# A change to a kernel

A Trainium2 kernel in raw Bass for eight cores. Each change is traced through the code before it is run; then its result is given, and at the end why.

## The inputs

From the reference program:

~~~python
kernel_name = 'mk_hybrid_d1_jaxref_1024_7cc195'
~~~

The reference program's inputs, by name, type and shape, before any split over the cores:

~~~text
L0_attn_a_x: float32 [8, 2048, 1024]
L0_attn_a_Wq: float32 [1024, 1024]
L0_attn_a_bq: float32 [1024]
L0_attn_a_Wk: float32 [1024, 1024]
L0_attn_a_bk: float32 [1024]
L0_attn_a_Wv: float32 [1024, 1024]
L0_attn_a_bv: float32 [1024]
L0_attn_b_Wq: float32 [1024, 1024]
L0_attn_b_Wk: float32 [1024, 1024]
L0_attn_b_Wv: float32 [1024, 1024]
L0_attn_b_gq: float32 [64]
L0_attn_b_gk: float32 [64]
L0_attn_b_Wo: float32 [1024, 1024]
L0_attn_b_bo: float32 [1024]
L0_attn_b_ln_w: float32 [1024]
L0_attn_b_ln_b: float32 [1024]
L0_ffn_Wg: float32 [1024, 8]
L0_ffn_A: float32 [8, 1024, 16]
L0_ffn_B: float32 [8, 16, 1024]
~~~

## The kernel

This version passes the check below. Parts that the changes do not touch are left out, as marked.

~~~python
from collections import namedtuple
import numpy as np
import concourse.bass as bass
import concourse.mybir as mybir
from concourse.bass_utils import run_bass_kernel_spmd
from concourse.ap import AP
F32 = mybir.dt.float32
BF16 = mybir.dt.bfloat16
AF = mybir.ActivationFunctionType
ALU = mybir.AluOpType
AX = mybir.AxisListType
D = 1024
DC = 8
H = 16
HP = 8
# ... lines 16 to 18 left out
T = 2048
TC = 16
# ... lines 21 to 24 left out
XS = 5
def Sems(nc, stage, names):
    return namedtuple(stage, names)(*[nc.alloc_semaphore(f"{stage}_{n}")
                                      for n in names.split()])
def build_core():
    nc = bass.Bass("TRN2", target_bir_lowering=False)
    dram = {"x": nc.dram_tensor("x", [T, D], F32, kind="ExternalInput")}
    for nm, shp in [("aWq", [D, D]), ("aWk", [D, D]), ("aWv", [D, D]),
                    ("abq", [D]), ("abk", [D]), ("abv", [D]),
                    ("bWq", [D, D]), ("bWk", [D, D]), ("bWv", [D, D]),
                    ("bWo", [D, D]), ("bgq", [HD]), ("bgk", [HD]),
                    ("bbo", [D]), ("blnw", [D]), ("blnb", [D]),
                    ("fWg", [D, NE]), ("fA", [NE, D, NR]), ("fB", [NE, NR, D])]:
        dram[nm] = nc.dram_tensor(nm, shp, F32, kind="ExternalInput")
# ... lines 39 to 44 stand in the diff
    ones_row = nc.alloc_sbuf_tensor([1, 512], BF16)
# ... lines 46 to 55 stand in the diff
    qkb = nc.alloc_sbuf_tensor([128, 2 * DC], F32)
    mhalf = nc.alloc_sbuf_tensor([128, 1], F32)
    mvB = nc.alloc_sbuf_tensor([128, 2 * TC], F32)
    mvC = nc.alloc_sbuf_tensor([128, 2 * TC], F32)
    mvD = nc.alloc_sbuf_tensor([128, 2 * TC], F32)
    veps = nc.alloc_sbuf_tensor([128, TC], F32)
    rsB = nc.alloc_sbuf_tensor([128, TC], F32)
    nmB = nc.alloc_sbuf_tensor([128, TC], F32)
# ... lines 64 to 71 left out
    nsum = nc.alloc_sbuf_tensor([128, 2], F32)
    sg8 = nc.alloc_sbuf_tensor([128, 2 * 8], F32)
    cw8 = nc.alloc_sbuf_tensor([128, 2 * 8], F32)
    AW = nc.alloc_sbuf_tensor([128, DC * AWN], BF16)
# ... lines 76 to 81 stand in the diff
    bqcol = nc.alloc_sbuf_tensor([128, DC], BF16)
    ntok = nc.alloc_sbuf_tensor([1, 1], BF16)
    st6 = nc.alloc_sbuf_tensor([128, 2 * 12], F32)
    scf1 = nc.alloc_sbuf_tensor([128, 1024], F32)
    scb1 = nc.alloc_sbuf_tensor([128, 1024], BF16)
    xt = nc.alloc_sbuf_tensor([128, XS * 1024], F32)
    brow = nc.alloc_sbuf_tensor([1, D], BF16)
    Wb0 = nc.alloc_sbuf_tensor([128, DC * 1024], BF16)
    fmA = nc.alloc_sbuf_tensor([128, DC * T], BF16)
    act2 = nc.alloc_sbuf_tensor([128, TC * 1024], BF16)
# ... lines 92 to 99 stand in the diff
    Qcirc = act3[:, 14336:16384]
    open_ = []
    def salloc(shape, dt_):
        g_ = nc.sbuf_tensor(shape, dt_)
        open_.append(g_)
        handle = g_.__enter__()
        return handle
# ... lines 107 to 110 left out
    bkrow = salloc([1, D], BF16)
    plrow = salloc([1, D], BF16)
    gch = salloc([128, 1024], BF16)
    rdb = salloc([128, 1024], BF16)
    sfree_all()
    xab = salloc([128, 2 * 1024], BF16)
    xaT = salloc([128, 2 * 1024], BF16)
# ... lines 118 to 130 stand in the diff
    usum = scf2[:, DC * TC:DC * TC + DC]
    bqcrow = scb1[0:1, 0:D]
    pA = nc.alloc_psum_tensor([128, 1024], F32)
    pB = nc.alloc_psum_tensor([128, 1024], F32)
    pP1 = nc.alloc_psum_tensor([128, 1024], F32)
    pP2 = nc.alloc_psum_tensor([128, 1024], F32)
    pAb = AP(pA.ap().tensor, 0, [[1024, 128], [1, 1024]]).bitcast(BF16)
    pBb = AP(pB.ap().tensor, 0, [[1024, 128], [1, 1024]]).bitcast(BF16)
    pTb = AP(pP2.ap().tensor, 0, [[1024, 128], [1, 1024]]).bitcast(BF16)
# ... lines 140 to 143 left out
    def psab(i):
        return pA if i % 2 == 0 else pB
    SROW = ((pA, 0), (pB, 0), (pP1, 0), (pP2, 0), (pA, 0), (pA, 512), (pB, 0), (pB, 512))
    def s_psum(r):
        ps, o = SROW[r]
# ... lines 149 to 166 left out
    def block_at(b):
        if b < 16:
            hp, q = b // 2, b % 2
# ... lines 170 to 175 stand in the diff
    def d_tp(k):
        return pTb[:, 1024:2048] if k < KIN else pEb[:, 0:1024]
    def d_h(k):
# ... lines 179 to 185 stand in the diff
    lnA = Sems(nc, "lnA", "ld0 ld1 ld2 ld3 ld4 st rt app mm ev us")
    sg = Sems(nc, "gramS", "row left ea ev")
    gp = Sems(nc, "gramP", "mm ev lmm lev")
    gh = Sems(nc, "gramH", "mm ea ev wr")
    sk = Sems(nc, "skew", "rd mm ea ev s3 circ")
    wq = Sems(nc, "wqT", "mm ea ev")
    mp = Sems(nc, "mproj", "mm ev bmm bev")
    lnA_ld = (lnA.ld0, lnA.ld1, lnA.ld2, lnA.ld3, lnA.ld4)
    ao = Sems(nc, "aout", "mm ev ld0 ld1 ld2 ld3 ld4")
    FFSEM = "st rt app tp xe hm gd gs hw tw we om oe"
# ... lines 196 to 202 stand in the diff
    ao_ld = (ao.ld0, ao.ld1, ao.ld2, ao.ld3, ao.ld4)
    ffB_st = (ffB.st0, ffB.st1, ffB.st2, ffB.st3, ffB.st4)
    ffD_ld = (ffD.ld0, ffD.ld1, ffD.ld2, ffD.ld3)
    ffD_st = (ffD.st0, ffD.st1, ffD.st2, ffD.st3)
    def xrow(k):
        return xt[:, 1024 * (k % XS):1024 * (k % XS) + 1024]
# ... lines 209 to 212 left out
    def half(buf, k, n=1024):
        return buf[:, n * (k % 2):n * (k % 2) + n]
    def pool_prog(g):
        n = 0
        def fence(instr):
            nonlocal n
            n += 1
            instr.then_inc(su.g, 1)
            g.wait_ge(su.g, n)
        ordered = 0
        def in_order(instr):
            nonlocal ordered
            ordered += 1
            instr.then_inc(su.pool, 1)
            g.wait_ge(su.pool, ordered)
        def wload(dst, name, sem):
# ... lines 229 to 235 left out
        def norm_root(st, rt, mv, rs_, nm_, k):
# ... lines 237 to 241 left out
            g.tensor_scalar(nm_[:, k:k + 1], mv[:, 2 * k:2 * k + 1], -1.0,
                            rs_[:, k:k + 1], ALU.mult, ALU.mult).then_inc(rt, 1)
# ... lines 244 to 249 left out
        g.affine_select(out=ident[:], in_=ident[:],
                        compare_op=ALU.not_equal, fill=1.0, base=0,
                        pattern=[[-1, 128]], channel_multiplier=1).then_inc(su.id, 1)
# ... lines 253 to 264 left out
        fence(g.iota(s0, pattern=[[-64, 2], [0, 64]], base=0,
                     channel_multiplier=1, allow_small_or_imprecise_dtypes=True))
        fence(g.tensor_scalar(s1, s0, 0.0, None, ALU.is_ge))
        fence(g.tensor_scalar(s2, s0, 64.0, None, ALU.is_lt))
        fence(g.tensor_tensor(E2rep[:], s1, s2, ALU.mult))
        fence(g.iota(s0[:, 0:2], pattern=[[-64, 2]], base=0,
                     channel_multiplier=1, allow_small_or_imprecise_dtypes=True))
# ... lines 272 to 277 stand in the diff
                    in_=dram["bgq"].ap()[:, None]).then_inc(su.gq1, 16)
        g.dma_start(out=gcol[0:64, 1:2],
                    in_=dram["bgk"].ap()[:, None]).then_inc(su.gk0, 16)
        g.dma_start(out=gcol[64:128, 1:2],
                    in_=dram["bgk"].ap()[:, None]).then_inc(su.gk1, 16)
        g.wait_ge(su.gq0, 16)
        g.wait_ge(su.gq1, 16)
        fence(g.tensor_scalar(gq2rep[:], E2rep[:], gcol[:, 0:1], None, ALU.mult))
# ... lines 286 to 296 stand in the diff
                    ).then_inc(wf.lw, 16)
        g.dma_start(out=lnbc[:], in_=AP(dram["blnb"], 0, [[1, 128], [128, DC]]),
                    allow_slow_non_contiguous=True
                    ).then_inc(wf.lb, 16)
        g.wait_ge(wf.lb, 16)
        g.tensor_copy(lnbh[:], lnbc[:]).then_inc(wf.bb, 1)
# ... lines 303 to 315 left out
        def double_norm_root(k):
            c0, c1 = slice(2 * k, 2 * k + 1), slice(2 * k + 1, 2 * k + 2)
            g.wait_ge(lnC.st, k + 1)
# ... lines 319 to 327 left out
            g.tensor_tensor(cfac[:, k:k + 1], swC[:, k:k + 1], r2C[:, c1], ALU.mult
                            ).then_inc(lnC.rt, 1)
        g.wait_ge(gh.mm, 1)
        g.wait_ge(wf.lw, 16)
        for it in range(TC + 1):
# ... lines 333 to 336 left out
            if it < TC:
                dc = it % DC
                dst = Wb1 if it < DC else Wb0
                g.wait_ge((wf.ld0, wf.ld1)[it % 2], 16 * (it // 2 + 1))
                g.tensor_scalar(dst[:, 1024 * dc:1024 * (dc + 1)], half(wst, it),
                                lnwc[:, dc:dc + 1], None, ALU.mult).then_inc(wf.fold, 1)
# ... lines 343 to 375 stand in the diff
                y.wait_ge(lnA.app, k - XS + 1)
            y.dma_start(out=xrow(k), in_=xrows(dram["x"], k)).then_inc(lnA_ld[k % XS], 16)
        y.wait_ge(gh.ea, 1)
        y.wait_ge(gh.ev, 1)
        for r in range(2):
            y.dma_start(out=AP(dskew, 1024 * r, [[2177, 128], [1, 1024]]),
                        in_=gch[:]).then_inc(gh.wr, 16)
        y.wait_ge(gh.wr, 32)
# ... lines 384 to 393 left out
        def load_x(k):
            if k >= XS:
                y.wait_ge(ffB_st[k % XS], 16 * (k // XS))
                y.wait_ge(lnC.app, k - XS + 1)
            else:
                y.wait_ge(lnA.app, TC)
            y.dma_start(out=xrow(k), in_=xrows(dram["x"], k)).then_inc(ao_ld[k % XS], 16)
        def load_w(i):
            if i >= 2:
                y.wait_ge(wf.fold, i - 1)
                y.wait_ge(wf.copy, i - 1)
            y.dma_start(out=half(wst, i),
                        in_=AP(dram["bWk" if i < DC else "bWq"], 128 * 1024 * (i % DC),
                               [[1024, 128], [1, 1024]])
                        ).then_inc((wf.ld0, wf.ld1)[i % 2], 16)
# ... lines 409 to 412 left out
        for it in range(TC + 3):
            if it >= 3:
                k = it - 3
                y.wait_ge(ffB.oe, k + 1)
                y.dma_start(out=xrows(dxb1, k), in_=xrow(k)).then_inc(ffB_st[k % XS], 16)
            if it + 2 < TC:
                load_w(it + 2)
            if XS <= it + 2 < TC:
                load_x(it + 2)
        def load_x1(k):
            if k == TC - 1:
                y.wait_ge(at.av, 32 * TC)
# ... lines 425 to 439 stand in the diff
                load_x1(k + 3)
            if k == 10:
                load_x1(TC - 1)
# ... lines 443 to 445 left out
    def tensor_prog(t):
        def norm_tp(app, k, buf, done, ps):
            t.wait_ge(app, k + 1)
# ... lines 449 to 463 left out
        def ffn_tw(ff, k, ps):
            t.wait_ge(ff.hw, k + 1)
            t.transpose(ps, half(hwb, k, 128), ident[:]).then_inc(ff.tw, 1)
# ... lines 467 to 469 left out
        def ffn_o(ff, k):
            t.wait_ge(ff.we, k + 1)
            if k >= 1:
                t.wait_ge(ff.oe, k)
            ffn_o_mm(k, pP1[:, 0:512], 0)
            ffn_o_mm(k, pP1[:, 512:1024], 1).then_inc(ff.om, 1)
# ... lines 476 to 484 left out
        t.wait_ge(su.id, 1)
        for k in range(TC):
            t.wait_ge(lnA.app, k + 1)
# ... lines 488 to 554 left out
        t.wait_ge(su.v, 1)
# ... lines 556 to 562 left out
        mm.then_inc(gp.lmm, 1)
        t.wait_ge(wl.aWk, 16)
        for j in range(DC):
            t.wait_ge(gp.ev, j + 1)
# ... lines 567 to 574 left out
        t.wait_ge(gp.lev, 1)
# ... lines 576 to 584 left out
        for g_ in range(DC):
            if g_ >= 4:
                t.wait_ge(wq.ev if g_ % 2 else wq.ea, (g_ - 4) // 2 + 1)
            for i in range(DC):
                mm = t.transpose(wq_psum(g_)[:, 128 * i:128 * (i + 1)],
# ... lines 590 to 598 stand in the diff
        t.matmul(pP1[0:1, 0:512], ones_col[:], rdb[:, 0:512], start=True, stop=True)
        t.matmul(pP1[0:1, 512:1024], ones_col[:], rdb[:, 512:1024],
# ... lines 601 to 607 stand in the diff
            for a in range(DC):
                mm = t.matmul(pP2[0:1, 512 * nn:512 * (nn + 1)], bqcol[:, a:a + 1],
                              Qcirc[:, 128 * a + 512 * nn:128 * a + 512 * (nn + 1)],
# ... lines 611 to 622 left out
        def aout(k):
            if k >= 1:
                t.wait_ge(ao.ev, k)
# ... lines 626 to 638 left out
            mm.then_inc(ao.mm, 1)
        def v_proj(k, nn):
            if k >= 1:
                t.wait_ge(bv.ev, 2 * (k - 1) + nn + 1)
            if nn == 0:
                t.wait_ge(lnC.ev, k + 1)
# ... lines 645 to 649 left out
            mm.then_inc(bv.mm, 1)
        def bias_cols(i):
            t.wait_ge(wf.copy, i + 1)
            t.wait_ge(ffB.we, i + 1)
            dc = i % DC
            ws = half(wub, i)
            for ec in range(DC):
# ... lines 657 to 662 stand in the diff
        t.wait_ge(wl.bWv, 16)
        t.wait_ge(wf.bb, 1)
        for it in range(TC + 3):
            if 1 <= it <= TC:
                if it >= 3:
                    t.wait_ge(lnC.ev, it - 2)
                norm_tp(ffB.app, it - 1, xab, ffB.tp, pTb)
            if it < TC:
                aout(it)
            if 1 <= it <= TC:
                if it >= 2:
                    t.wait_ge(wf.acc, it - 1)
# ... lines 675 to 680 stand in the diff
            if 1 <= it <= TC:
                ffn_tw(ffB, it - 1, pW)
            if it >= 3:
                v_proj(it - 3, 1)
# ... lines 685 to 764 stand in the diff
                                   T * hp + 128 * sc:T * hp + 128 * (sc + 1)],
                              act2[64 * a:64 * a + 64, q0:q0 + 512],
                              start=True, stop=True)
            mm.then_inc(at.al, 1)
        def key_sums(i):
            b, sc = i // TC, i % TC
            hp, _ = block_at(b)
            if sc == 0 and b >= 2:
                t.wait_ge(at.ev, b - 1)
            for a in range(2):
                mm = t.matmul(pP1[64 * a:64 * a + 64, 512 * (b % 2):512 * (b % 2) + 512],
                              act1[:, 1024 * sc + 128 * hp + 64 * a:
                                   1024 * sc + 128 * hp + 64 * (a + 1)],
                              RB[:, 1024 * (i % 4) + 512 * a:
                                 1024 * (i % 4) + 512 * (a + 1)],
                              start=(sc == 0), stop=(sc == TC - 1))
# ... lines 781 to 787 stand in the diff
            if b > 16 + KIN:
                t.wait_ge(ffD.oe, 2 * KIN)
            t.matmul(pP2[:, 512:1024], gq2rep[:], act2[:, q0:q0 + 512],
                     start=True, stop=True).then_inc(at.gm, 1)
        def wo_mm(f, j, ps):
            tc, nn = f // 2, f % 2
            if j < HP:
                return t.matmul(ps, colT[:, T * j + 128 * tc:T * j + 128 * (tc + 1)],
                                Wb1[:, 1024 * j + 512 * nn:1024 * j + 512 * (nn + 1)],
# ... lines 797 to 817 stand in the diff
            if w < KIN and sc in (3, 8):
                f = 2 * w + (sc == 8)
                t.wait_ge(wo.ev, f)
# ... lines 821 to 826 stand in the diff
                if sc == 3 and w == 8:
                    t.wait_ge(at.ev, 24)
            if w < KIN and sc in WO_STEPS:
                for j in WO_STEPS[sc]:
                    mm = wo_mm(2 * w + (sc >= 8), j, pP2[:, 0:512])
                    if j == HP:
                        mm.then_inc(wo.mm, 1)
            if 0 <= k < KIN:
                if sc == 2:
                    if k >= 1:
                        t.wait_ge(ffD.oe, 2 * k)
                    t.wait_ge(at.ge, b)
# ... lines 839 to 849 left out
                elif sc == 13:
                    t.wait_ge(ffD.we, k + 1)
                    t.wait_ge(wo.ev, 2 * min(w + 1, KIN))
                    ffn_o_mm(k, pP2[:, 0:512], 0).then_inc(ffD.om, 1)
                elif sc == 14:
                    t.wait_ge(at.ge, b + 1)
                    ffn_o_mm(k, pP2[:, 512:1024], 1).then_inc(ffD.om, 1)
        def wo_tile(w):
            for f in (2 * w, 2 * w + 1):
# ... lines 859 to 863 left out
                wo_mm(f, HP, ps).then_inc(wo.mm, 1)
# ... lines 865 to 868 left out
        def tail_h(k):
            if k > KIN:
                t.wait_ge(ffD.we, k)
            ffn_h(ffD, k, d_h(k))
        def tail_o(k):
            t.wait_ge(ffD.we, k + 1)
            t.wait_ge(ffD.oe, 2 * k)
            for nn in range(2):
                ffn_o_mm(k, pP2[:, 512 * nn:512 * (nn + 1)], nn).then_inc(ffD.om, 1)
        t.wait_ge(at.sg, 32 * TC)
        t.wait_ge(at.ev, 32)
        t.wait_ge(at.ge, 32)
# ... lines 881 to 895 left out
    def vector_prog(v):
# ... lines 897 to 912 left out
        def gate_apply(ff, k, ps):
# ... lines 914 to 921 left out
            v.tensor_tensor(half(hwb, k, 128).rearrange("p (e r) -> p e r", e=NE),
                            ps[:, 0:NE * NR].rearrange("p (e r) -> p e r", e=NE),
                            cwv, ALU.mult).then_inc(ff.hw, 1)
        def gate_tp(ff, k, ps, out_per_tile):
# ... lines 926 to 928 left out
            v.tensor_copy(half(hwT, k, 128), ps).then_inc(ff.we, 1)
        def ffn_add(ff, k, xv):
            v.wait_ge(ff.om, k + 1)
            v.tensor_tensor(xv, pP1[:], xv, ALU.add).then_inc(ff.oe, 1)
        def evict(dst, ps, mm, n, ev):
            v.wait_ge(mm, n)
            v.tensor_copy(dst, ps).then_inc(ev, 1)
        for k in range(TC + 2):
            if k < TC:
                v.wait_ge(lnA_ld[k % XS], 16 * (k // XS + 1))
# ... lines 939 to 944 left out
        v.drain()
        v.tensor_reduce(usum, AP(ured.tensor, ured.offset,
                                 [ured.ap[0], [1, DC], [DC, TC]]), AX.X, ALU.add)
        v.drain()
# ... lines 949 to 955 left out
        def p_evict(j):
            v.wait_ge(gp.mm, j + 1)
            v.scalar_tensor_tensor(prow(j), bvb[:], usum[:, j:j + 1], psab(j)[:],
                                   ALU.mult, ALU.add).then_inc(gp.ev, 1)
# ... lines 960 to 969 left out
        l_evict(6)
        for j in range(2, DC):
            p_evict(j)
# ... lines 973 to 981 stand in the diff
                xv = xrow(it)
                v.wait_ge(ao.mm, it + 1)
                v.wait_ge(ao_ld[it % XS], 16 * (it // XS + 1))
                v.tensor_tensor(xv, pA[:], xv, ALU.add).then_inc(ao.ev, 1)
            if it >= 1:
                gate_top(ffB, it - 1, pH)
            if it < TC:
                v.drain()
                row_stats(xrow(it), mvB, it, ffB.st)
            if it >= 1:
# ... lines 992 to 994 left out
                qv = qkb[:, DC * (i // DC):DC * (i // DC) + DC]
                v.wait_ge(wf.mm, i + 1)
                if i % DC == 0:
                    v.tensor_copy(qv, pCol).then_inc(wf.acc, 1)
                else:
                    v.tensor_tensor(qv, pCol, qv, ALU.add).then_inc(wf.acc, 1)
# ... lines 1001 to 1030 stand in the diff
            v.wait_ge(wo.mm, f + 1)
            if nn == 0:
                v.wait_ge(ffD_ld[xdslot(w)], 16 * (w // 3 + 1) if w < TC - 1 else 16)
            xv = xdrow(w)[:, 512 * nn:512 * (nn + 1)]
            v.tensor_tensor(xv, ps, xv, ALU.add).then_inc(wo.ev, 1)
        def d_apply(k):
            v.wait_ge(ffD.rt, k + 1)
            if k >= 2:
                v.wait_ge(ffD.tp, k - 1)
            v.tensor_scalar(half(xab, k), xdrow(k), mvD[:, 2 * k:2 * k + 1],
                            rsD[:, k:k + 1], ALU.subtract, ALU.mult).then_inc(ffD.app, 1)
        def d_tp_copy(k):
# ... lines 1043 to 1045 left out
            v.tensor_copy(half(xaT, k), d_tp(k)).then_inc(ffD.xe, 1)
        def d_add(k, nn):
            xv = xdrow(k)[:, 512 * nn:512 * (nn + 1)]
            v.wait_ge(ffD.om, 2 * k + nn + 1)
            v.tensor_tensor(xv, pP2[:, 512 * nn:512 * (nn + 1)], xv, ALU.add
                            ).then_inc(ffD.oe, 1)
        def gated_sums(b):
            _, o = block_at(b)
            v.wait_ge(at.av, TC * (b + 1))
            v.drain()
# ... lines 1056 to 1064 stand in the diff
                gated_sums(b - 1)
            if 0 <= k < KIN:
                d_tp_copy(k)
# ... lines 1068 to 1073 stand in the diff
            v.wait_ge(at.gm, b + 1)
            v.tensor_copy(gqs, pP2[:, 512:1024]).then_inc(at.ge, 1)
            if 0 <= w < KIN:
                wo_add(2 * w + 1)
                v.drain()
# ... lines 1079 to 1086 left out
        def tile_stats(w):
            v.drain()
# ... lines 1089 to 1108 left out
    def scalar_prog(s):
        def row_apply(ff_rt, k, xv, buf, free, rs_, nm_, app):
# ... lines 1111 to 1113 left out
            s.activation(half(buf, k), xv, AF.Identity, bias=nm_, scale=rs_
                         ).then_inc(app, 1)
        def row_tp(ff, k, ps):
# ... lines 1117 to 1119 left out
            s.activation(half(xaT, k), ps, AF.Copy).then_inc(ff.xe, 1)
        def gate_sig(ff, k, ps):
            s.wait_ge(ff.gd, k + 1)
            s.activation(half(sg8, k, 8), ps[:, NE * NR:AWN], AF.Sigmoid,
                         bias=nsum[:, k % 2:k % 2 + 1], scale=2.0).then_inc(ff.gs, 1)
        for k in range(TC + 1):
            if k < TC:
                s.wait_ge(lnA.rt, k + 1)
                s.activation(act1[:, 1024 * k:1024 * (k + 1)], xrow(k), AF.Identity,
                             bias=nmB[:, k:k + 1], scale=rsB[:, k:k + 1]
# ... lines 1130 to 1144 left out
        def evict(dst, ps, mm, n, ev):
            s.wait_ge(mm, n)
            s.activation(dst, ps, AF.Copy).then_inc(ev, 1)
# ... lines 1148 to 1162 left out
        def v_evict(k, nn):
            s.wait_ge(bv.mm, 2 * k + nn + 1)
            s.activation(act1[:, 1024 * k + 512 * nn:1024 * k + 512 * (nn + 1)],
                         pB[:, 512 * nn:512 * (nn + 1)], AF.Copy,
                         scale=cfac[:, k:k + 1]).then_inc(bv.ev, 1)
        for it in range(TC + 3):
# ... lines 1169 to 1178 left out
            if 2 <= it <= TC + 1:
                k = it - 2
                s.wait_ge(lnC.mm, k + 1)
                s.activation(AP(fmA.ap().tensor, 128 * k,
                                [[DC * T, 128], [T, 8], [1, 128]]),
                             pTb[:, 0:1024].rearrange("p (j q) -> p j q", j=8),
                             AF.Copy).then_inc(lnC.ev, 1)
            if it < TC:
                row_apply(ffB.rt, it, xrow(it), xab, ffB.tp, rsB[:, it:it + 1],
                          nmB[:, it:it + 1], ffB.app)
# ... lines 1189 to 1216 stand in the diff
        for i in range(32 * TC):
            s.wait_ge(at.al, i + 1)
            if i >= 4:
                s.wait_ge(at.av, i - 3)
            s.activation(RB[:, 1024 * (i % 4):1024 * (i % 4) + 1024], psab(i)[:],
                         AF.Sigmoid, bias=-THRESH * SHARP, scale=SHARP
                         ).then_inc(at.sg, 1)
            b, sc = i // TC, i % TC
# ... lines 1225 to 1235 left out
    with nc.Block() as block:
        @block.tensor
        def _(t):
            tensor_prog(t)
        @block.vector
        def _(v):
            vector_prog(v)
        @block.scalar
        def _(s):
            scalar_prog(s)
        @block.gpsimd
        def _(g):
            pool_prog(g)
        @block.sync
        def _(y):
# ... lines 1251 to 1262 left out
def kernel(**inputs):
    B = inputs["L0_attn_a_x"].shape[0]
# ... lines 1265 to 1276 left out
~~~

## The check

Each version is built for the chip and then run in the instruction-level simulator with its race detector on. The run must end, and the outputs must be finite and agree with the reference within bounds. A version can fail by a data race, a semaphore race, a deadlock, NaN or inf, wrong values, a read of memory that it has not written, or a refusal by the build. The simulator fills memory that was never written with NaN and refuses most reads of bytes that still belong to an earlier tile. The race detector takes semaphore waits and drains, with what follows from them, as order. Queue order serves between TensorE's matmuls and transposes, except in the row-tile case below; on another engine it does not order a compute instruction's write after an earlier compute instruction's read, whatever the distance. It also counts as data races, when nothing orders them, two engines on one PSUM bank and 32-partition quadrant, reads included; two matmuls from different row tiles of one tiling mode into one bank and quadrant; and two Pool instructions in which different Q7 cores both read or both write the same 16 partitions, the cores being counted from each operand's start partition. A wait on an engine's compute instruction covers its earlier compute instructions. Most reads of SBUF or PSUM bytes last written under another tensor's name are refused, padding included.

## Change 1, to the kernel above

~~~diff
--- before.py
+++ after.py
@@ -39,6 +39,7 @@
     dy = nc.dram_tensor("y", [T, D], F32, kind="ExternalOutput")
     dskew = nc.dram_tensor("skew", [128 * 2177], BF16, kind="Internal")
     ds3 = nc.dram_tensor("s3", [3 * D], BF16, kind="Internal")
+    drn = nc.dram_tensor("rn", [24 * 4096], F32, kind="Internal")
     dxb1 = nc.dram_tensor("xb1", [T, D], F32, kind="Internal")
     def xrows(dt_, tc):
         return dt_.ap()[128 * tc:128 * (tc + 1), :]
@@ -46,10 +47,7 @@
     ones_col = nc.alloc_sbuf_tensor([128, 1], BF16)
     ident = nc.alloc_sbuf_tensor([128, 128], BF16)
     E2rep = nc.alloc_sbuf_tensor([128, 128], BF16)
-    E4 = nc.alloc_sbuf_tensor([128, 128], BF16)
-    Z4 = nc.alloc_sbuf_tensor([128, 128], BF16)
-    Ebc = nc.alloc_sbuf_tensor([128, 128], BF16)
-    nlo = nc.alloc_sbuf_tensor([128, 1], F32)
+    identf = nc.alloc_sbuf_tensor([128, 128], F32)
     lnwc = nc.alloc_sbuf_tensor([128, DC], F32)
     lnbc = nc.alloc_sbuf_tensor([128, DC], F32)
     lnbh = nc.alloc_sbuf_tensor([128, DC], BF16)
@@ -76,6 +74,11 @@
     B_all = nc.alloc_sbuf_tensor([128, D], BF16)
     gq2rep = nc.alloc_sbuf_tensor([128, 128], BF16)
     E2C = nc.alloc_sbuf_tensor([128, 2], F32)
+    E2b = nc.alloc_sbuf_tensor([128, 2], BF16)
+    rr = nc.alloc_sbuf_tensor([128, 2 * 32], F32)
+    graw = nc.alloc_sbuf_tensor([128, 32], F32)
+    gat = nc.alloc_sbuf_tensor([128, 32], F32)
+    rT = nc.alloc_sbuf_tensor([32, 2 * 128], F32)
     gk2 = nc.alloc_sbuf_tensor([128, 2], BF16)
     gcol = nc.alloc_sbuf_tensor([128, 2], F32)
     usumb = nc.alloc_sbuf_tensor([128, DC], BF16)
@@ -92,8 +95,9 @@
     Wb1 = nc.alloc_sbuf_tensor([128, DC * 1024], BF16)
     act1 = nc.alloc_sbuf_tensor([128, TC * 1024], BF16)
     act3 = nc.alloc_sbuf_tensor([128, TC * 1024], BF16)
-    colT = fmA
+    colT = act2
     RB = AP(xt.ap().tensor, 0, [[XS * 1024, 128], [1, 2048]]).bitcast(BF16)
+    Rb = xt[:, 2048:5120]
     wst = AP(act3.ap().tensor, 8192, [[TC * 1024, 128], [1, 4096]]).bitcast(F32)
     xnb = AP(scf1.ap().tensor, 0, [[1024, 128], [1, 1024]]).bitcast(BF16)
     wub = act3[:, 12288:14336]
@@ -118,13 +122,8 @@
     hwb = salloc([128, 2 * 128], BF16)
     hwT = salloc([128, 2 * 128], BF16)
     sfree_all()
-    sqb = salloc([128, 2 * 2048], BF16)
-    hlb = salloc([128, 512], BF16)
-    gat = salloc([128, 2 * 32], F32)
-    ssb = scf1[:, 0:512]
-    hib = xnb[:, 1024:1536]
-    tmb = xnb[:, 1536:2048]
-    gqs = ssb
+    sqb = salloc([128, 8 * 512], BF16)
+    gqs = scf1[:, 0:512]
     bvb = scf1
     scf2 = AP(scb1.ap().tensor, 0, [[1024, 128], [1, 1024]]).bitcast(F32)
     ured = scf2[:, 0:DC * TC]
@@ -170,6 +169,44 @@
         else:
             hp, q = b % HP, 2 + (b - 16) // HP
         return hp, T * hp + 512 * q
+    JOBS = [jb for hp in range(HP) for jb in (("K", hp), ("A", hp))]
+    JOBS += [("B", hp) for hp in range(HP)]
+    NJ = len(JOBS)
+    CHUNKS = [(j, c) for j in range(NJ) for c in range(4 if JOBS[j][0] == "K" else 2)]
+    NCH = len(CHUNKS)
+    END = [sum(4 if kind == "K" else 2 for kind, _ in JOBS[:j + 1]) for j in range(NJ)]
+    PRE = END[JOBS.index(("K", 2))]
+    JPRE = 4
+    def job_tiles(j):
+        return 16 if JOBS[j][0] == "K" else 8
+    def job_ended(n):
+        return [j for j in range(JPRE, NJ) if END[j] == n]
+    def chunk_dst(n):
+        j, c = CHUNKS[n]
+        kind, hp = JOBS[j]
+        o = T * hp + 512 * c + (1024 if kind == "B" else 0)
+        return (act3 if kind == "K" else act2)[:, o:o + 512]
+    def chunk_bias(n):
+        kind, hp = JOBS[CHUNKS[n][0]]
+        return qkb[:, hp:hp + 1] if kind == "K" else qkb[:, DC + hp:DC + hp + 1]
+    def chunk_sq(n):
+        return sqb[:, 512 * (n % 8):512 * (n % 8) + 512]
+    def chunk_ps(n):
+        if n >= PRE:
+            return pP2[:, 0:512]
+        return psab(n // 2)[:, 512 * (n % 2):512 * (n % 2) + 512]
+    def chunk_rb(n):
+        j, c = CHUNKS[n]
+        o = 512 * c + (0 if JOBS[j][0] == "K" else 2048)
+        return Rb[:, o:o + 512]
+    SUMMED = [JPRE + sum(5 * (END[j] - PRE) + 4 < i for j in range(JPRE, NJ))
+              for i in range(TC * 32)]
+    TURNED = [(i > 1) + (i > 3) + 2 + sum(5 * (END[j] - PRE + 3) + 1 < i
+                                          for j in range(JPRE, NJ))
+              for i in range(TC * 32)]
+    SCALED = {0: 2, 4: 3, 8: 4, 12: 5, 16: 6}
+    SCALED.update({2 * TC * hp: END[JOBS.index(("A", hp))] for hp in range(1, HP)})
+    SCALED.update({TC * (2 * HP + hp): END[JOBS.index(("B", hp))] for hp in range(HP)})
     KIN = 12
     WO_STEPS = {3: (0, 1, 2), 4: (3, 4, 5), 5: (6,), 6: (7, 8),
                 8: (0, 1), 9: (2, 3), 10: (4, 5), 11: (6, 7, 8)}
@@ -179,7 +216,7 @@
         return (pP2 if k < KIN else pP1)[:, 512:512 + AWN]
     def d_w(k):
         return (pTb if k < KIN else pEb)[:, 1536:1664]
-    su = Sems(nc, "setup", "v id pool g gq0 gq1 gk0 gk1 et ee")
+    su = Sems(nc, "setup", "v id pool g gq0 gq1 gk0 gk1")
     wl = Sems(nc, "wload", "aWk aWv aWq abk abv bvb abq bWv bWo bbo")
     wf = Sems(nc, "wfold", "lw lb bb ld0 ld1 fold copy mm acc")
     fw = Sems(nc, "ffnw", "wg wa wb")
@@ -196,7 +233,7 @@
     ffB = Sems(nc, "ffB", FFSEM + " st0 st1 st2 st3 st4")
     lnC = Sems(nc, "lnC", "st rt app mm ev")
     bv = Sems(nc, "bv", "mm ev")
-    pr = Sems(nc, "prep", "pj sq ss rt rv rs bc nm gm ge vs")
+    pr = Sems(nc, "prep", "pj sq ce sp ss cl rt tr te wr rk rq nm vs")
     at = Sems(nc, "att", "al sg av gm ge ev")
     wo = Sems(nc, "wo", "mm ev")
     ffD = Sems(nc, "ffD", FFSEM + " ld0 ld1 ld2 ld3 st0 st1 st2 st3")
@@ -272,6 +309,9 @@
         fence(g.tensor_scalar(s1[:, 0:2], s0[:, 0:2], 0.0, None, ALU.is_ge))
         fence(g.tensor_scalar(s2[:, 0:2], s0[:, 0:2], 64.0, None, ALU.is_lt))
         fence(g.tensor_tensor(E2C[:], s1[:, 0:2], s2[:, 0:2], ALU.mult))
+        fence(g.tensor_copy(E2b[:], E2C[:]))
+        fence(g.tensor_copy(identf[:], ident[:]))
+        fence(g.memset(rr[:], 1.0))
         g.dma_start(out=gcol[0:64, 0:1],
                     in_=dram["bgq"].ap()[:, None]).then_inc(su.gq0, 16)
         g.dma_start(out=gcol[64:128, 0:1],
@@ -286,11 +326,6 @@
         g.wait_ge(su.gk0, 16)
         g.wait_ge(su.gk1, 16)
         fence(g.tensor_scalar(gk2[:], E2C[:], gcol[:, 1:2], None, ALU.mult))
-        fence(g.memset(E4[:], 0.0))
-        fence(g.tensor_copy(AP(E4.ap().tensor, 0, [[128, 128], [32, 4], [2, 2], [1, 2]]),
-                            AP(E2C.ap().tensor, 0, [[2, 128], [0, 4], [0, 2], [1, 2]])))
-        fence(g.memset(Z4[:], 0.0))
-        fence(g.memset(AP(Z4.ap().tensor, 2, [[128, 128], [32, 4], [1, 2]]), -1.0))
         assert n == SETUP_G
         g.dma_start(out=lnwc[:], in_=AP(dram["blnw"], 0, [[1, 128], [128, DC]]),
                     allow_slow_non_contiguous=True
@@ -343,33 +378,53 @@
                 if it >= 2:
                     g.wait_ge(wf.mm, it - 1)
                 g.tensor_copy(half(wub, it), half(wst, it)).then_inc(wf.copy, 1)
-        def v_scale(u):
-            g.wait_ge(pr.ge, u + 1)
-            if u == 0:
+        def job_root(j):
+            m = 2 * job_tiles(j)
+            g.wait_ge(pr.cl, j + 1)
+            v_ = half(rr, j, 32)[:, 0:m]
+            root = g.tensor_tensor(v_, v_, AP(mhalf.ap().tensor, 0, [[1, 128], [0, m]]),
+                                   ALU.pow)
+            root.then_inc(pr.rt, 1)
+            if JOBS[j][0] == "K":
+                g.wait_ge(pr.rt, j + 1)
+                in_order(g.tensor_tensor(
+                    gat[:].rearrange("p (t a) -> p t a", a=2),
+                    graw[:].rearrange("p (t a) -> p t a", a=2),
+                    AP(rr.ap().tensor, 32 * (j % 2), [[64, 128], [1, TC], [TC, 2]]),
+                    ALU.mult))
+        def v_scale(hp):
+            if hp == 0:
                 g.wait_ge(bv.ev, 2 * TC)
-            vv = AP(act1.ap().tensor, 128 * u,
+            vv = AP(act1.ap().tensor, 128 * hp,
                     [[TC * 1024, 128], [1024, TC], [64, 2], [1, 64]])
-            gb = AP(gat.ap().tensor, gat.ap().offset + 32 * (u % 2),
-                    [[gat.ap().ap[0][0], 128], [2, TC], [1, 2], [0, 64]])
-            g.tensor_tensor(vv, vv, gb, ALU.mult).then_inc(pr.vs, 1)
-        for u in range(16):
-            if u == 8:
-                g.wait_ge(pr.pj, 32)
+            gb = AP(gat.ap().tensor, 0, [[32, 128], [2, TC], [1, 2], [0, 64]])
+            in_order(g.tensor_tensor(vv, vv, gb, ALU.mult))
+        def square(n):
+            g.wait_ge(pr.ce, n - PRE + 1)
+            if CHUNKS[n - 8][0] >= 0:
+                g.wait_ge(pr.ss, CHUNKS[n - 8][0] + 1)
+            g.tensor_tensor(chunk_sq(n), chunk_dst(n), chunk_dst(n), ALU.mult
+                            ).then_inc(pr.sp, 1)
+        for hp in range(JPRE // 2):
+            job_root(2 * hp)
+            job_root(2 * hp + 1)
+            v_scale(hp)
+            g.nop().then_inc(pr.vs, 1)
+        for n in range(PRE, NCH + 2):
+            for j in job_ended(n - 1):
+                job_root(j)
+                if JOBS[j][0] == "A":
+                    v_scale(JOBS[j][1])
+                    g.nop().then_inc(pr.vs, 1)
+            if n < NCH:
+                square(n)
+            if n == END[JOBS.index(("K", HP - 1))]:
+                g.wait_ge(pr.pj, n)
                 wload(Wb1, "bWo", wl.bWo)
                 bload("bbo", wl.bbo)
-            g.wait_ge(pr.rv, u + 1)
-            in_order(g.tensor_copy(hib, ssb))
-            in_order(g.tensor_scalar(tmb, hib, nlo[:, 0:1], None, ALU.mult))
-            if u >= 1:
-                g.wait_ge(pr.bc, 4 * u)
-            else:
-                g.wait_ge(su.ee, 2)
-            g.tensor_tensor(hlb[:], ssb, tmb, ALU.add).then_inc(pr.rs, 1)
-            if 3 <= u <= 10:
-                v_scale(u - 3)
         for k in range(TC):
             norm_root(ffD.st, ffD.rt, mvD, rsD, nmD, k)
-    SETUP_G = 16
+    SETUP_G = 15
     def sync_prog(y):
         for k in range(TC):
             if k >= XS:
@@ -425,15 +480,33 @@
             elif k >= 3:
                 y.wait_ge(ffD_st[k % 3], 16 * (k // 3))
             else:
-                y.wait_ge(lnC.app, TC)
-                for j in range(XS):
-                    y.wait_ge(ffB_st[j], 64 if j == 0 else 48)
+                y.wait_ge(ffB_st[2 + k], 48)
+                y.wait_ge(pr.nm, NCH if k == 2 else END[JOBS.index(("K", HP - 1))])
             y.dma_start(out=xdrow(k), in_=xrows(dxb1, k)).then_inc(ffD_ld[xdslot(k)], 16)
         def store_y(k):
             y.wait_ge(ffD.oe, 2 * (k + 1))
             y.dma_start(out=xrows(dy, k), in_=xdrow(k)).then_inc(ffD_st[xdslot(k)], 16)
-        for k in range(3):
-            load_x1(k)
+        y.wait_ge(lnC.app, TC)
+        for j in range(2, XS):
+            y.wait_ge(ffB_st[j], 48)
+        for j in range(NJ):
+            key, w = JOBS[j][0] == "K", 128 * job_tiles(j)
+            y.wait_ge(pr.te, j + 1)
+            y.dma_start(out=AP(drn, 4096 * j, [[128, 2 * job_tiles(j)], [1, 128]]),
+                        in_=half(rT, j, 128)[0:2 * job_tiles(j), :]).then_inc(pr.wr, 16)
+            y.wait_ge(pr.wr, 16 * (j + 1))
+            if j >= 2:
+                prev = j - 2 if j < 2 * HP else j - 1
+                y.wait_ge(pr.nm, max(END[prev], 6))
+            o = 0 if key else 2048
+            for a in range(2):
+                y.dma_start(out=Rb[64 * a:64 * a + 64, o:o + w],
+                            in_=AP(drn, 4096 * j + a * w, [[0, 64], [1, w]])
+                            ).then_inc(pr.rk if key else pr.rq, 16)
+            if j == 18:
+                load_x1(0)
+                load_x1(1)
+        load_x1(2)
         for k in range(TC):
             store_y(k)
             if k + 3 < TC - 1:
@@ -590,9 +663,6 @@
                                  act3[:, 1024 * i + 128 * g_:1024 * i + 128 * (g_ + 1)],
                                  ident[:])
             mm.then_inc(wq.mm, 1)
-        t.wait_ge(su.g, SETUP_G)
-        t.transpose(pTb[:, 0:128], E4[:], ident[:])
-        t.transpose(pTb[:, 128:256], Z4[:], ident[:]).then_inc(su.et, 1)
         t.wait_ge(sk.rd, 16)
         t.wait_ge(gh.ea, 1)
         t.wait_ge(gh.ev, 1)
@@ -601,7 +671,8 @@
                  start=True, stop=True).then_inc(sk.mm, 1)
         t.wait_ge(sk.circ, 16)
         t.wait_ge(wl.abq, 16)
-        t.wait_ge(su.ee, 2)
+        t.wait_ge(gp.lev, 1)
+        t.wait_ge(su.g, SETUP_G)
         t.wait_ge(wq.ea, 4)
         t.wait_ge(wq.ev, 4)
         for nn in range(2):
@@ -657,6 +728,62 @@
                 mm = t.matmul(pCol[:, ec:ec + 1], ws[:, 128 * ec:128 * (ec + 1)],
                               lnbh[:, dc:dc + 1], start=True, stop=True)
             mm.then_inc(wf.mm, 1)
+        def chunk(n, part=range(DC)):
+            kind, hp = JOBS[CHUNKS[n][0]]
+            W_ = Wb1 if kind == "K" else Wb0
+            if part[0] == 0:
+                if n == 0:
+                    t.wait_ge(wf.fold, 8)
+                    t.wait_ge(ao.ev, TC)
+                elif n == 2:
+                    t.wait_ge(bv.ev, 2 * TC)
+                    t.wait_ge(lnC.ev, TC)
+                    t.wait_ge(wf.fold, 16)
+                elif n > PRE:
+                    t.wait_ge(pr.ce, n - PRE)
+                elif 4 <= n < PRE:
+                    t.wait_ge(pr.sq, n - 3)
+            c = CHUNKS[n][1] + (2 if kind == "B" else 0)
+            for dc in part:
+                mm = t.matmul(chunk_ps(n),
+                              W_[:, 1024 * dc + 128 * hp:1024 * dc + 128 * (hp + 1)],
+                              fmA[:, T * dc + 512 * c:T * dc + 512 * (c + 1)],
+                              start=(dc == 0), stop=(dc == DC - 1))
+            if part[-1] == DC - 1:
+                mm.then_inc(pr.pj, 1)
+        def bank_free(sums, turns, gates):
+            t.wait_ge(pr.cl, sums)
+            t.wait_ge(pr.te, turns)
+            if gates:
+                t.wait_ge(at.ge, gates)
+        def job_sums(j, turns, gates):
+            kind, hp = JOBS[j]
+            if j == 0:
+                t.wait_ge(su.g, SETUP_G)
+                t.wait_ge(ffB.we, TC)
+                t.wait_ge(wf.acc, 2 * DC)
+            else:
+                bank_free(j, turns, gates)
+            if END[j] <= PRE:
+                t.wait_ge(pr.sq, END[j])
+            else:
+                t.wait_ge(pr.sp, END[j] - PRE)
+            n0 = END[j] - job_tiles(j) // 4
+            for tc in range(job_tiles(j)):
+                n = n0 + tc // 4
+                tok = slice(128 * (tc % 4), 128 * (tc % 4) + 128)
+                mm = t.matmul(pP2[:, 512 + 2 * tc:512 + 2 * tc + 2], chunk_sq(n)[:, tok],
+                              E2b[:, 0:2], start=True, stop=True)
+                if kind == "K":
+                    mm = t.matmul(pP2[:, 544 + 2 * tc:544 + 2 * tc + 2],
+                                  chunk_dst(n)[:, tok], gk2[:, 0:2],
+                                  start=True, stop=True)
+            mm.then_inc(pr.ss, 1)
+        def job_turn(j, sums, gates):
+            bank_free(sums, j, gates)
+            t.wait_ge(pr.rt, j + 1)
+            t.matmul(pP2[0:32, 640:768], half(rr, j, 32), identf[:], start=True, stop=True
+                     ).then_inc(pr.tr, 1)
         t.wait_ge(fw.wg, 16)
         t.wait_ge(fw.wa, 16 * DC)
         t.wait_ge(fw.wb, 16)
@@ -675,6 +802,9 @@
                 ffn_h(ffB, it - 1, pH)
             if it >= 3:
                 v_proj(it - 3, 0)
+            if it == TC + 1:
+                chunk(0)
+                chunk(1)
             if 2 <= it <= TC + 1:
                 t.wait_ge(ffB.xe, min(it, TC))
                 norm_tp(lnC.app, it - 2, xnb, lnC.mm, pTb)
@@ -685,80 +815,44 @@
             if 1 <= it <= TC:
                 bias_cols(it - 1)
                 ffn_o(ffB, it - 1)
-        def proj(u, c):
-            ec = u % DC
-            W_ = Wb1 if u < DC else Wb0
-            if c == 0 and ec == 0:
-                t.wait_ge(wf.fold, 8 if u < DC else 16)
-            if u >= 1:
-                t.wait_ge(pr.sq, 4 * (u - 1) + c + 1)
-            else:
-                t.wait_ge(ao.ev, TC)
-                t.wait_ge(bv.ev, 2 * TC)
-                t.wait_ge(lnC.ev, TC)
-            ps = psab(c // 2)[:, 512 * (c % 2):512 * (c % 2) + 512]
-            for dc in range(DC):
-                mm = t.matmul(ps, W_[:, 1024 * dc + 128 * ec:1024 * dc + 128 * (ec + 1)],
-                              fmA[:, T * dc + 512 * c:T * dc + 512 * (c + 1)],
-                              start=(dc == 0), stop=(dc == DC - 1))
-            mm.then_inc(pr.pj, 1)
-        def norm_sums(u):
-            t.wait_ge(pr.sq, 4 * u + 4)
-            if u >= 1:
-                t.wait_ge(pr.rt, u)
-            else:
-                t.wait_ge(ffB.oe, TC)
-            for c in range(4):
-                mm = t.matmul(pP1[32 * c:32 * c + 32, 0:512], E4[:, 0:32],
-                              sqb[:, 2048 * (u % 2) + 512 * c:
-                                  2048 * (u % 2) + 512 * (c + 1)],
-                              start=True, stop=True)
-            mm.then_inc(pr.ss, 1)
-        def norm_spread(u, c):
-            if c == 0:
-                t.wait_ge(pr.rs, u + 1)
-            k = 4 * u + c
-            if k >= 2:
-                t.wait_ge(pr.nm, k - 1)
-            else:
-                t.wait_ge(ffB.we, TC)
-                t.wait_ge(wf.acc, 2 * DC)
-                t.wait_ge(su.ee, 2)
-            t.matmul(pP2[:, 512 * (c % 2):512 * (c % 2) + 512],
-                     Ebc[32 * c:32 * c + 32, :], hlb[32 * c:32 * c + 32, :],
-                     start=True, stop=True).then_inc(pr.bc, 1)
-        def gate_k(u):
-            t.wait_ge(pr.nm, 4 * (u + 1))
-            if u >= 1:
-                t.wait_ge(pr.ge, u)
-            for tc in range(TC):
-                mm = t.matmul(pP1[:, 512 + 2 * tc:512 + 2 * tc + 2],
-                              act3[:, T * u + 128 * tc:T * u + 128 * (tc + 1)],
-                              gk2[:, 0:2], start=True, stop=True)
-            mm.then_inc(pr.gm, 1)
-        for u in range(19):
-            if u < 16:
-                proj(u, 0)
-            if 1 <= u <= 16:
-                norm_sums(u - 1)
-            if 3 <= u <= 18:
-                norm_spread(u - 3, 2)
-                norm_spread(u - 3, 3)
-            if u < 16:
-                proj(u, 1)
-            if 2 <= u <= 17:
-                norm_spread(u - 2, 0)
-                norm_spread(u - 2, 1)
-            if u < 16:
-                proj(u, 2)
-            if 3 <= u < 11:
-                gate_k(u - 3)
-            if u < 16:
-                proj(u, 3)
+        chunk(2)
+        chunk(3)
+        chunk(4)
+        job_sums(0, 0, 0)
+        chunk(5)
+        chunk(6)
+        job_sums(1, 0, 0)
+        chunk(7)
+        chunk(8)
+        job_turn(0, 2, 0)
+        chunk(9)
+        job_turn(1, 2, 0)
+        chunk(10)
+        job_sums(2, 2, 0)
+        chunk(11)
+        chunk(12)
+        job_sums(3, 2, 0)
+        for n in range(13, PRE):
+            chunk(n)
+        def kq_step(i):
+            m, r = i // 5, i % 5
+            gates = (i + 4) // TC
+            if i in (1, 3):
+                job_turn(2 + i // 2, 4, gates)
+            if r < 4 and PRE + m < NCH:
+                chunk(PRE + m, range(2 * r, 2 * r + 2))
+            if r == 4:
+                for j in job_ended(PRE + m):
+                    job_sums(j, TURNED[i], gates)
+            if r == 1:
+                for j in job_ended(PRE + m - 3):
+                    job_turn(j, SUMMED[i], gates)
         def scores(i):
             b, sc = i // TC, i % TC
             hp, q0 = block_at(b)
             ps = psab(i)
+            if i in SCALED:
+                t.wait_ge(pr.nm, SCALED[i])
             for a in range(2):
                 mm = t.matmul(ps[:, 512 * a:512 * (a + 1)],
                               act3[64 * a:64 * a + 64,
@@ -781,7 +875,9 @@
             mm.then_inc(at.av, 1)
         def gate_q(b):
             _, q0 = block_at(b)
-            if b >= 1:
+            if b <= 2 * HP:
+                bank_free(SUMMED[TC * b + 12], TURNED[TC * b + 12], b)
+            else:
                 t.wait_ge(at.ge, b)
             if b >= 17:
                 t.wait_ge(ffD.we, min(b - 16, KIN))
@@ -797,21 +893,22 @@
                                 start=(j == 0), stop=False)
             return t.matmul(ps, ones_row[0:1, 0:128], brow[0:1, 512 * nn:512 * (nn + 1)],
                             start=False, stop=True)
-        t.wait_ge(pr.nm, 64)
-        t.wait_ge(pr.sq, 64)
+        t.wait_ge(ffB.oe, TC)
+        t.wait_ge(pr.sq, PRE)
         for i in range(32 * TC + 2):
             if i >= 2:
                 t.wait_ge(at.sg, i - 1)
             if i < 32 * TC:
                 scores(i)
-            if i == 2:
-                t.wait_ge(pr.vs, HP)
-                t.wait_ge(pr.ge, HP)
+            if i >= 2 and (i - 2) % (2 * TC) == 0 and i < 2 * TC * HP:
+                t.wait_ge(pr.vs, i // (2 * TC) + 1)
             if i >= 2:
                 key_sums(i - 2)
             b, sc = i // TC, i % TC
             if sc == 11 and b < 32:
                 gate_q(b)
+            if b <= 16:
+                kq_step(i)
             if b < 16 or b == 32:
                 continue
             w, k = b - 16, b - 17
@@ -821,6 +918,7 @@
                 if sc == 3 and k >= 1:
                     t.wait_ge(ffD.oe, 2 * k)
                 if sc == 3 and w == 0:
+                    t.wait_ge(pr.ce, NCH - PRE)
                     t.wait_ge(at.ev, 16)
                     t.wait_ge(wl.bWo, 16)
                     t.wait_ge(wl.bbo, 16)
@@ -973,9 +1071,6 @@
         evict(gch[:, 512:1024], pP1[:, 512:1024], gh.mm, 1, gh.ev)
         for g_ in range(1, DC, 2):
             evict(act1[:, 1024 * g_:1024 * (g_ + 1)], wq_psum(g_), wq.mm, g_ + 1, wq.ev)
-        v.wait_ge(su.et, 1)
-        v.tensor_copy(Ebc[:], pTb[:, 0:128]).then_inc(su.ee, 1)
-        v.tensor_copy(nlo[:], pTb[:, 128:129]).then_inc(su.ee, 1)
         evict(srow[0:1, 512:1024], pP1[0:1, 512:1024], sk.mm, 1, sk.ev)
         for it in range(TC + 1):
             if it < TC:
@@ -1001,30 +1096,60 @@
                 ffn_add(ffB, it - 1, xrow(it - 1))
                 v.drain()
                 row_stats(xrow(it - 1), mvC, it - 1, lnC.st)
-        def norm_scale(u, c):
-            dst = act3 if u < DC else act2
-            o = T * (u % DC) + 512 * c
-            v.wait_ge(pr.bc, 4 * u + c + 1)
-            v.tensor_tensor(dst[:, o:o + 512], dst[:, o:o + 512],
-                            pP2[:, 512 * (c % 2):512 * (c % 2) + 512],
-                            ALU.mult).then_inc(pr.nm, 1)
-        for u in range(19):
-            if 3 <= u <= 18:
-                norm_scale(u - 3, 2)
-                norm_scale(u - 3, 3)
-            if 1 <= u <= 16:
-                v.wait_ge(pr.rt, u)
-                v.tensor_scalar(ssb, ssb, 1e-12, None, ALU.max)
-                v.drain()
-                v.reciprocal(ssb, ssb).then_inc(pr.rv, 1)
-            if 2 <= u <= 17:
-                norm_scale(u - 2, 0)
-                norm_scale(u - 2, 1)
-            if 3 <= u < 11:
-                v.wait_ge(pr.gm, u - 2)
-                if u >= 5:
-                    v.wait_ge(pr.vs, u - 4)
-                v.tensor_copy(half(gat, u - 3, 32), pP1[:, 512:544]).then_inc(pr.ge, 1)
+        def job_clamp(j):
+            m = job_tiles(j)
+            v.wait_ge(pr.ss, j + 1)
+            if j >= 2:
+                v.wait_ge(pr.tr, j - 1)
+            if JOBS[j][0] == "K":
+                if j >= 2:
+                    v.wait_ge(pr.vs, j // 2)
+                v.tensor_copy(graw[:], pP2[:, 544:576])
+            v.tensor_scalar(AP(rr.ap().tensor, 32 * (j % 2), [[64, 128], [1, m], [m, 2]]),
+                            pP2[:, 512:512 + 2 * m].rearrange("p (t a) -> p t a", a=2),
+                            1e-24, None, ALU.max).then_inc(pr.cl, 1)
+        def job_evict(j):
+            v.wait_ge(pr.tr, j + 1)
+            if j >= 2:
+                v.wait_ge(pr.wr, 16 * (j - 1))
+            v.tensor_copy(half(rT, j, 128), pP2[0:32, 640:768]).then_inc(pr.te, 1)
+        def chunk_scale(n):
+            j = CHUNKS[n][0]
+            if JOBS[j][0] == "K":
+                v.wait_ge(pr.rk, 32 * (j // 2 + 1))
+            else:
+                v.wait_ge(pr.rq, 32 * (j // 2 + 1 if j < 2 * HP else j - HP + 1))
+            v.tensor_tensor(chunk_dst(n), chunk_dst(n), chunk_rb(n), ALU.mult
+                            ).then_inc(pr.nm, 1)
+        def job_scale(j):
+            for n in range(END[j] - job_tiles(j) // 4, END[j]):
+                chunk_scale(n)
+        def kq_step(i):
+            m, r = i // 5, i % 5
+            if r == 4 and PRE + m < NCH:
+                v.wait_ge(pr.pj, PRE + m + 1)
+                v.tensor_scalar(chunk_dst(PRE + m), pP2[:, 0:512], chunk_bias(PRE + m),
+                                None, ALU.add).then_inc(pr.ce, 1)
+            if r == 0:
+                for j in job_ended(PRE + m - 1):
+                    job_clamp(j)
+            if i in (2, 4):
+                job_evict(2 + i // 4)
+            if i in (15, 17):
+                job_scale(2 + i // 17)
+            if r == 2:
+                for j in job_ended(PRE + m - 3):
+                    job_evict(j)
+                for j in job_ended(PRE + m - 5):
+                    job_scale(j)
+        job_clamp(0)
+        job_clamp(1)
+        job_evict(0)
+        job_evict(1)
+        job_clamp(2)
+        job_clamp(3)
+        for n in (0, 4, 1, 2, 3, 5):
+            chunk_scale(n)
         def wo_add(f):
             w, nn = f // 2, f % 2
             ps = pP2[:, 0:512] if w < KIN else psab(w)[:, 512 * nn:512 * (nn + 1)]
@@ -1056,9 +1181,19 @@
             v.tensor_tensor(colT[:, o:o + 512], pP1[:, 512 * (b % 2):512 * (b % 2) + 512],
                             gqs, ALU.mult).then_inc(at.ev, 1)
             v.drain()
-        v.wait_ge(pr.rs, 16)
-        for b in range(32):
+        for i in range(16 * TC):
+            b, sc = i // TC, i % TC
+            if sc == 2 and b >= 1:
+                gated_sums(b - 1)
+            if sc == 12:
+                v.wait_ge(at.gm, b + 1)
+                v.tensor_copy(gqs, pP2[:, 512:1024]).then_inc(at.ge, 1)
+            kq_step(i)
+        for b in range(16, 32):
             w, k = b - 16, b - 17
+            if b == 16:
+                for i in range(16 * TC, 16 * TC + 5):
+                    kq_step(i)
             if 0 <= k < KIN:
                 d_apply(k)
             if b >= 1:
@@ -1068,6 +1203,9 @@
                 gate_top(ffD, k, d_h(k))
             if 0 <= w < KIN:
                 wo_add(2 * w)
+            if b == 16:
+                for i in range(16 * TC + 5, 17 * TC):
+                    kq_step(i)
             if 0 <= k < KIN:
                 gate_apply(ffD, k, d_h(k))
                 gate_tp(ffD, k, d_w(k), 2)
@@ -1189,28 +1327,13 @@
             if it >= 3:
                 v_evict(it - 3, 1)
         s.wait_ge(wf.acc, 2 * DC)
-        for u in range(17):
-            ec, _ = u % DC, 0
-            dst = act3 if u < DC else act2
-            if u < 16:
-                bcol = qkb[:, u:u + 1]
-                if u >= 2:
-                    s.wait_ge(pr.ss, u - 1)
-            for c in range(4):
-                if c == 1 and u >= 1:
-                    s.wait_ge(pr.ss, u)
-                    if u >= 2:
-                        s.wait_ge(pr.rs, u - 1)
-                    s.activation(ssb, pP1[:, 0:512], AF.Sqrt).then_inc(pr.rt, 1)
-                if u == 16:
-                    continue
-                ps = psab(c // 2)[:, 512 * (c % 2):512 * (c % 2) + 512]
-                s.wait_ge(pr.pj, 4 * u + c + 1)
-                s.activation(dst[:, T * ec + 512 * c:T * ec + 512 * (c + 1)], ps,
-                             AF.Identity, bias=bcol)
-                s.activation(sqb[:, 2048 * (u % 2) + 512 * c:
-                                 2048 * (u % 2) + 512 * (c + 1)], ps,
-                             AF.Square, bias=bcol).then_inc(pr.sq, 1)
+        for n in range(PRE):
+            s.wait_ge(pr.pj, n + 1)
+            if n >= 8:
+                s.wait_ge(pr.ss, CHUNKS[n - 8][0] + 1)
+            s.activation(chunk_dst(n), chunk_ps(n), AF.Identity, bias=chunk_bias(n))
+            s.activation(chunk_sq(n), chunk_ps(n), AF.Square, bias=chunk_bias(n)
+                         ).then_inc(pr.sq, 1)
         s.wait_ge(lnC.app, TC)
         s.wait_ge(ffB.st0, 64)
         s.wait_ge(ffB.st1, 48)
~~~

### Trace

1. The diff in order.
 - Adds DRAM `drn`. Drops `E4`, `Z4`, `Ebc`, `nlo`. Adds `identf`, `E2b`, `rr`, `graw`, `gat`, `rT`.
 - `colT` moves to `act2`. `Rb` is `xt[:, 2048:5120]`. `sqb` becomes 8 slots of 512.
 - Adds the job tables, `SUMMED`, `TURNED`, `SCALED`, and new `prep` semaphores.
 - Pool: roots, `v_scale`, squares. Sync: norm rows through `drn` into `Rb`. Tensor: `chunk`, `job_sums`, `job_turn`, `kq_step`. Vector: clamp, evict, scale. Scalar: only `PRE` chunks.

2. Tables. Jobs K0, A0, K1, A1, ... end at 4, 6, 10, 12, 16, 18, 22, 24, ..., 46, 48; B0 to B7 end at 50 to 64. `PRE` = 16, `NCH` = 64, `NJ` = 24. `drn` holds 24 × 4096 elements, and a K job stores 32 × 128 = 4096. Four fences leave and three come, so `SETUP_G` = 15 matches.

3. Setup. `identf` copies `ident`, written by a Pool instruction with no wait of its own shown. Later `fence` waits on Pool completions cover it. `E2b`, `identf`, `rr` and `gk2` reach TensorE through `t.wait_ge(su.g, SETUP_G)`. Columns 16 to 31 of the odd `rr` half keep 1.0, so a turn of all 32 columns reads only written bytes.

4. Layout. The clamp puts (t, a) at `a*m + t`; the turn makes that the row; the store puts it at `128*(a*m+t)+p = a*w + token`. The reload reads `4096*j + a*w` into partitions 64a to 64a+63, the right head. `gat` reads `rr` as (t, a) with steps 1 and `TC`, right for K jobs. A maximum at 1e-24 then power -0.5 equals the former floor of 1e-12 on the root.

5. First projections. `chunk(0)` and `chunk(1)` at `it == TC+1` write `pA`. Is it free, and is `fmA` ready? `ao.ev` ≥ 16 frees `pA`; `v_proj(14, 0)` waited `lnC.ev` ≥ 15, and tokens 0 to 1023 need 8 tiles. `chunk(2)` waits `bv.ev` 32, `lnC.ev` 16, `fold` 16 before `pB`. Chunk n from 4 to 15 waits `sq` ≥ n-3, the last reader of its bank.

6. `sqb` overlays `xab` and `xaT`. Scalar writes slots after `pj`, behind the tensor reads of those buffers. Chunk n ≥ 8 waits for the sums of chunk n-8's job, on Scalar and on Pool: square(16) waits `ss` ≥ 3 for chunk 8. Last sums come at i = 244; `d_apply(0)` starts at b = 17, behind the last clamp. No overlap remains.

7. Start-up. Tensor: sums 0, sums 1 (`cl` ≥ 1), turn 0 (`cl` ≥ 2), turn 1 (`te` ≥ 1), sums 2 (`te` ≥ 2), sums 3 (`cl` ≥ 3). Vector: clamps 0, 1, evicts 0, 1, clamp 2 (`tr` ≥ 1, `vs` ≥ 1), clamp 3. Pool gives `vs` = 1 after roots 0 and 1 and `v_scale(0)`. Each wait looks backward. The nop raising `vs` follows `in_order`'s completion wait, so the Trainium skill's warning in "PSUM — Partial Sum Buffer" about a nop ahead of unfinished work does not bite.

8. Upper bank of `pP2` in the steps. Sums run at i = 5E+4, turns at 5(E+3)+1, with E = END-PRE, always even; both are even steps. `gate_q` runs at sc 11 before `kq_step` and waits for `SUMMED[16b+12]`. Does that count include a sum issued after it on the same queue? Only for an event at 16b+11, which is odd; the initial turns are at 1 and 3. None falls there, so neither self-wait nor overwrite of an uncopied gate exists. From sc 12, `gates` = b+1 covers the copy. Clamp and evict follow at i+1, no later than sc 11, before Vector's sc 12 gate wait. A middle trip: job 5 sums at 14, clamps at 15; turn 4 at 16 asks `SUMMED[16]` = 6 and `te` ≥ 4, both reachable.

9. Lower bank. Chunk n > 16 waits `ce` ≥ n-16. Chunk 16 follows `lnC.ev` 16. `wo_mm` follows `ce` ≥ 48, and Vector gives the 48th at i = 239, before b = 16 sc 3. Accumulation shares no bank with the upper-bank starts.

10. `rr` reuse. Clamp j waits turn j-2, but Pool also reads `rr` for `gat`. For K jobs `vs` ≥ j//2 covers this. Clamp 16 is a B job with no `vs` wait: does it overwrite half 0 under K7's `gat` multiply? It waits `ss` ≥ 17, whose sums wait `sp` ≥ 34, square(49); Pool issued that after `in_order` saw the multiply complete. The gap closes through that chain.

11. DMAs. Each `wr` is awaited before the next, so `wr` is unambiguous; `rT` waits for store j-2. Both reloads of a job make 32, and the next same-kind job waits `nm` of the previous user. For j = 2 and 3 the value 6 covers the order 0, 4, 1, 2, 3, 5. For B jobs `prev = j-1` is right, and `rq` is 32 × 9 at j = 16. The Trainium skill in "DMA: Bandwidth & Descriptors" asks for the full completion count between dependent DMAs, which `wr` supplies.

12. `SCALED`. i = 0 needs chunks 0 and 4, `nm` 2; steps 4, 8, 12 bring key chunks; 16 brings chunk 5. hp 1 needs 12, made at i = 15 and 17. A2 is scaled at 37, wanted at 64. A7 at 187, wanted at 224. B0 at 197, wanted at 256. B7 at 267, wanted at 368. `v_scale` follows the A root, always ahead of its key sums.

13. `colT = act2`. `gated_sums(b)` overwrites exactly block b's queries. Its `at.av` wait comes after scores, and `gqs` follows `gate_q`. Projections keep `fmA` intact. Pool squares of those columns ended before `nm`.

14. `load_x1`. Rows 0 and 1 wait `nm` 46 and row 2 waits 64, matching the key and query parts of `Rb` if `xdrow` uses slots 2 to 4; its definition is left out. Stores of `dxb1` rows 0 and 1 finished before loads 5 and 6 of `xt`. Later rows follow attention steps that lie behind Scalar's store waits.

15. At b = 16 Vector runs steps 256 to 260, evicting turn 23, then `gated_sums(15)`, `wo_add(0)`, then to 271 before gate 16. Of these, Tensor's sc 3 needs only `at.ev` 16, so no cycle arises.

16. Space. Permanent growth is 2052 - 772 bytes, about 1.3 KiB. The total cannot be formed because declarations are left out. The fp32 turn has a 32-column stationary operand and a 128-column output in one bank.

17. No fault stands. The riskiest access is the shared upper bank of `pP2`, closed by `bank_free` with the parity found in step 8; next is clamp 16, closed by `sp`. Remaining doubt is space and the unseen `xdrow`. The forecast is a pass.

Verdict before the run: it passes the check (chance of passing: 80 in 100).

### Result

The version passed the check.

## Why change 1 passed

A near version failed with a data race:

~~~text
RaceCondition: Single-core race (core 0)
WRITE(scb1_86) without proper synchronization with prior op READ(scb1_86) which is Pool instruction #66, but this WRITE is only synchronized with Pool instructions through #60.
Prior Instruction I-10926 :  PL TensorTensor out=[dt.bfloat16@E2rep_46_set:[[128, 128], [1, 128]]] in=[dt.float32@scb1_86_set+384:[[512, 128], [1, 128]], dt.float32@scb1_86_set+256:[[512, 128], [1, 128]]] op=AluOpType.mult  update:S[setup_g]++1
Current Instruction I-8876 : ACT Activation out=[dt.bfloat16@scb1_86_set:[[1024, 1], [1, 1024]]] in=[dt.float32@pP2_108_set:[[1024, 1], [1, 1024]], 0, 1, 0] func=ActivationFunctionType.Copy  update:S[mproj_bev]++1
~~~

From that version to this one:

~~~diff
--- before.py
+++ after.py
@@ -673,4 +673,5 @@
         t.wait_ge(wl.abq, 16)
         t.wait_ge(gp.lev, 1)
+        t.wait_ge(su.g, SETUP_G)
         t.wait_ge(wq.ea, 4)
         t.wait_ge(wq.ev, 4)
~~~

The weakest point is the reuse of `scb1`. Pool's setup takes its temporaries there, and later ScalarE writes `bqcrow = scb1[0:1, 0:D]`.

The near version's message names the pair. I-10926 is Pool's multiply into `E2rep`, reading fp32 elements 256 to 511 of `scb1`, bytes 1024 to 2047 of each partition. I-8876 is the ScalarE Copy that writes 1024 bf16 elements, bytes 0 to 2047 of partition 0, and raises `mproj_bev`. It was ordered only through Pool instruction #60, not #66.

The two versions differ in one line, `t.wait_ge(su.g, SETUP_G)`, ahead of the matmuls whose result that Copy evicts. `fence` raises `su.g` for each instruction it wraps, the `E2rep` multiply among them. The wait at 15 therefore puts that read before the matmuls, and the Copy reads their PSUM output.

The kernel before the change had the order from the same kind of wait earlier in TensorE's program: `t.wait_ge(su.g, SETUP_G)`, at 16, stood ahead of the `E4` and `Z4` transposes, and these matmuls came after it. The chain over `su.et`, the Vector copies and `su.ee` at 2 led from the same wait. The change removes that wait together with the transposes, and `gp.lev` alone did not replace it.

The deciding rule is the check's, shown by the message: a write needs semaphore order after an earlier read by another engine.

On a chip. No chip run of this version is shown, and a pass in the simulator leaves that open.

The trace in hindsight. The forecast was right. The trace missed the point that the near version exposes: step 3 uses the `su.g` wait only for `identf`, `E2b`, `rr` and `gk2`, and no step lists what the removed `su.g` and `su.ee` waits had ordered or looks at `scb1`. The pass settles the doubts about space and the slots of `xdrow` for the checker. Step 14 rested on the unprinted `xdrow`, step 16 on unprinted declarations, and step 6 on the overlay of `sqb` with `xab` and `xaT`. Steps 8 and 10 close real risks: recounted, sums and turns after the start fall on even steps against odd gate steps, and square 49 follows K7's gate multiply.

To carry over. When a change removes a helper computation together with its semaphores, list every buffer reuse that those waits also ordered, setup scratch included, and find for each the wait that now orders the later write after the earlier read.
